# A change to a kernel

A Trainium2 kernel in raw Bass. Each change is traced through the code before it is run; then its result is given, and at the end why.

## The inputs

From the reference program:

~~~python
kernel_name = 'mk_gnn_ffn_d2_gnn_r16_cf9c41'
~~~

The reference program's inputs, by name, type and shape:

~~~text
x: float32 [625, 768]
src: int32 [10000]
dst: int32 [10000]
edge_type_34: int32 [10000]
L0_gnn_W1: float32 [768, 768]
L0_gnn_a_src1: float32 [8, 96]
L0_gnn_a_dst1: float32 [8, 96]
L0_gnn_b1: float32 [768]
L0_gnn_W2: float32 [768, 768]
L0_gnn_a_src2: float32 [1, 768]
L0_gnn_a_dst2: float32 [1, 768]
L0_gnn_b2: float32 [768]
L0_ffn_v_w: float32 [768]
L0_ffn_v_b: float32 []
L0_ffn_gate_w: float32 [768, 8]
L0_ffn_gate_b: float32 [8]
L0_ffn_w1: float32 [8, 768, 192]
L0_ffn_b1: float32 [8, 192]
L0_ffn_w2: float32 [8, 192, 768]
L0_ffn_b2: float32 [8, 768]
L0_ffn_out_w: float32 [2, 768]
L0_ffn_out_b: float32 [768]
L0_ffn_bk_scale: float32 [768]
L1_gnn_W_rel: float32 [34, 768, 768]
L1_gnn_W_root: float32 [768, 768]
L1_gnn_b_rgcn: float32 [768]
L1_gnn_W_gcn: float32 [768, 768]
L1_gnn_b_gcn: float32 [768]
L1_ffn_Wr: float32 [768, 8]
L1_ffn_w1: float32 [8, 768, 192]
L1_ffn_w3: float32 [8, 768, 192]
L1_ffn_w2: float32 [8, 192, 768]
L1_ffn_s1: float32 [768, 192]
L1_ffn_s3: float32 [768, 192]
L1_ffn_s2: float32 [192, 768]
~~~

## The kernel

This version passes the check below. Parts that the changes do not touch are left out, as marked.

~~~python
import concourse.bass as bass
from concourse import mybir
from contextlib import ExitStack, contextmanager
N, D = 625, 768
P = 125
T = N // P
K = D // 128
EDGES = 10000
EP = 125
ET = EDGES // EP
REL = 34
HEADS, HC = 8, D // 8
# ... lines 13 to 16 left out
BC = 25
GT = EDGES // T // 128 + 2
GE = GT * 128
AHEAD = 8
RT = 2
MORE = -(-N // 128) - RT
LIST = 1000
# ... lines 24 to 41 stand in the diff
    ("turn4", [0, 2, 2, 1]), ("relations", [REL + EXTRA, REL, REL + EXTRA, REL]),
    ("messages", [2, 1, 1, 1]), ("gcn_sum", [1, 2, 2, 1]), ("gcn_w", [0, 0, 2, 3]),
# ... lines 44 to 48 left out
ITEMS = [(None, t) for t in range(SH)] + [(e, j) for e in range(NE) for j in range(RT)] + [(MORE_OF, 0)]
OWN = SH + NE * RT + 1
LISTS_AT = [None, None, SH, SH + 1]
RANKS_FROM = SH
# ... lines 53 to 64 left out
def ranked(n):
    k, rest = divmod(n - RANKS_FROM, 2)
    return k if rest == 0 and 0 <= k < NE else None
def at(i, b, per, more=0):
# ... lines 69 to 71 left out
BEFORE, _n = {}, [0, 0, 0, 0]
for _name, _jobs in STAGES:
    BEFORE[_name] = list(_n)
    _n = [a + b for a, b in zip(_n, _jobs)]
# ... lines 76 to 83 stand in the diff
GROUPS2 = [(0, 1), (1, 3), (3, 5)]
TURN4 = [(1, 0), (2, 0), (3, 0), (1, 1), (2, 1)]
STD_BEFORE = {1: 0, 2: 1, 3: 1 + T, 4: 1 + 2 * T}
class Track:
    def __init__(self, eng, own):
        self.eng, self.own, self.n, self.extra = eng, own, 0, None
    def __call__(self, ins):
        ins.then_inc(self.own, 1)
        self.n += 1
# ... lines 93 to 100 stand in the diff
    @contextmanager
    def turns(self, n, signals):
        start = self.n
        with self.eng.Fori(0, n) as i:
            self.extra = i * signals
            yield i
        assert self.n - start == signals, (self.n - start, signals)
        self.extra = None
        self.n = start + signals * n
def build(nc, x, src, dst, etype, w):
    f32, f32r, bf16 = mybir.dt.float32, mybir.dt.float32r, mybir.dt.bfloat16
    i32, u32, i16 = mybir.dt.int32, mybir.dt.uint32, mybir.dt.int16
    ALU, ACT, AX = mybir.AluOpType, mybir.ActivationFunctionType, mybir.AxisListType
# ... lines 114 to 126 left out
    with ctx:
        def sb(name, shape, dt=f32, where=ctx):
            return where.enter_context(nc.sbuf_tensor(name, shape, dt))
        def sem(name):
            return ctx.enter_context(nc.semaphore(name))
        x_res = sb("x_res", [P, T, D])
        xn_all = sb("xn", [128, T, D])
        xn = xn_all[0:P, :, :]
        xT = sb("xT", [128, K, N])
        counts = sb("counts", [P, T, N + REL])
        cnt = counts[:, :, 0:N]
        ident = sb("ident", [128, 128])
        ones = sb("ones", [128, 128])
# ... lines 140 to 146 left out
        t5 = sb("t5", [P, 8, T])
        dinv = sb("dinv", [P, T])
        evw = sb("evw", [EP, ET])
        dstf = sb("dstf", [EP, ET])
        zidx = sb("zidx", [EP, ET], u32)
        iota_all = sb("iota16", [128, T * 128], i16)
        iota16 = iota_all[0:P, :]
        rec = sb("rec", [EP, ET, 4])
# ... lines 155 to 161 stand in the diff
        pos = sb("pos", [P, T, REL + 1])
        poscol = sb("poscol", [P, T])
        more_n = sb("more_n", [1, 2], i32)
        rest_n = more_n[:, 1:2]
# ... lines 166 to 172 left out
        before16, ones16 = sb("before16", [P, P], bf16), sb("ones16", [P, P], bf16)
# ... lines 174 to 176 left out
        PS = ctx.enter_context(nc.psum_tensor("PS", [128, 8 * BANK], f32))
        def slot(q):
            return PS[:, q * 2 * BANK:(q + 1) * 2 * BANK]
        full = [sem(f"slot{q}_full") for q in range(4)]
        free = [sem(f"slot{q}_free") for q in range(4)]
        act_step, dve_step, pool_step = sem("act_step"), sem("dve_step"), sem("pool_step")
        consts_ready = sem("consts_ready")
# ... lines 184 to 190 stand in the diff
        h_ready, cols_ready, r_ready = sem("h_ready"), sem("cols_ready"), sem("r_ready")
        exps_ready, probs_ready, agg_taken = sem("exps_ready"), sem("probs_ready"), sem("agg_taken")
        sums_ready = sem("sums_ready")
        elu_in, elu_exp = sem("elu_in"), sem("elu_exp")
        logits_in, logits_exp = sem("logits_in"), sem("logits_exp")
        deg_ready, deg_sqrt = sem("deg_ready"), sem("deg_sqrt")
# ... lines 197 to 205 left out
        tables_ready = sem("tables_ready")
# ... lines 207 to 230 left out
        begun = sem("begun")
        out_stored = sem("out_stored")
        g = ExitStack()
        with g:
            negm = sb("negm", [P, T, N], f32, g)
# ... lines 236 to 239 left out
            al = sb("al", [P, T, 2, HEADS], f32, g)
            al_low = sb("al_low", [P, T, HEADS], f32, g)
            exp_of_one = sb("exp_of_one", [P, 1], f32, g)
            rcol = [sb(f"rcol{b}", [P, T, 2], f32, g) for b in range(2)]
            smax = sb("smax", [P, 5, T], f32, g)
# ... lines 245 to 248 left out
            smore = sb("smore", [1, 2, MANY], f32, g)
            ran = sb("ran", [P, 3, REL], f32, g)
            gcount = sb("gcount", [P, 2, T], f32, g)
            gmax = sb("gmax", [1, 1], f32, g)
            rel_row = sb("rel_row", [P, 3, REL], f32, g)
            with ExitStack() as edges:
# ... lines 255 to 267 stand in the diff
        with g:
            hT = sb("hT", [128, FK + 2, N], f32, g)
# ... lines 270 to 282 left out
            S = sb("S", [BC, BC + 2, 8], f32, g)
# ... lines 284 to 352 left out
            earlier = sb("earlier", [P, T, N], f32, g)
# ... lines 354 to 370 left out
        def extra_of(eng, m, what, first=0):
# ... lines 372 to 376 left out
        def further_tiles(eng, tile, number=rest_n, most=MANY - EXTRA):
# ... lines 378 to 380 left out
                    tile(m)
        def elu_of(t):
# ... lines 383 to 388 stand in the diff
            sp.dma_start(eint[:, 0, :], src.rearrange("(p j) -> p j", j=ET)).then_inc(ld_edges, 16)
            sp.dma_start(eint[:, 1, :], dst.rearrange("(p j) -> p j", j=ET)).then_inc(ld_edges, 16)
            sp.dma_start(eint[:, 2, :], etype.rearrange("(p j) -> p j", j=ET)).then_inc(ld_edges, 16)
            sp.dma_start(x_res[:, :, :], x.rearrange("(t p) d -> p t d", p=P)).then_inc(ld_x, 16)
# ... lines 393 to 402 left out
            sp.wait_ge(tables_ready, INV_TABLE)
            sp.dma_start(inv_dram.rearrange("(t p r) o -> p t (r o)", p=P, r=REL), inv[:, :, :]).then_inc(inv_stored, 16)
# ... lines 405 to 416 left out
            with sp.If(total > FEW):
                for n in range(FEW, MANY, FEW):
                    rows = min(FEW, MANY - n) * 128
# ... lines 420 to 531 left out
            def load_dynamic2(e, w13_signal, w2e_signal):
# ... lines 533 to 535 left out
                sp.dma_start(w2e[NE % RING][:, :, :], v2[bass.ds(e, 1)].rearrange("e p c d -> p (e c) d")).then_inc(w2e_signal, 16)
# ... lines 537 to 546 left out
            for t in range(T):
                sp.wait_ge(tile_done, t + 1)
                for first, end in ((0, EVEN), (EVEN, P)):
                    sp.dma_start(out[t * P + first:t * P + end, :], x_res[first:end, t, :]).then_inc(out_stored, 16)
            sp.wait_ge(out_stored, 32 * T)
        @block.gpsimd
# ... lines 553 to 558 stand in the diff
            step.do(pool.memset(ident[:, :], 0.0))
            step.do(pool.affine_select(out=ident[:, :], in_=ident[:, :], compare_op=ALU.not_equal, fill=1.0,
                                       base=0, pattern=[[-1, 128]], channel_multiplier=1))
            pool.sem_inc(consts_ready, 1)
# ... lines 563 to 565 left out
            step.do(pool.memset(before[:, :], 1.0))
            step.do(pool.affine_select(out=before[:, :], in_=before[:, :], compare_op=ALU.is_gt, fill=0.0,
# ... lines 568 to 580 stand in the diff
                for n in range(AHEAD):
                    pool.indirect_dma_start(evwb[:, n:n + 1], None, inv_dram,
# ... lines 583 to 585 left out
                pool.wait_ge(evw_loaded, j * (16 * AHEAD) + 16 * AHEAD)
                step(pool.tensor_copy(evw[:, bass.ds(j * AHEAD, AHEAD)], evwb[:, :]))
                pool.wait_ge(rows_loaded, j * (16 * AHEAD) + 16 * AHEAD)
                step.do(pool.tensor_copy(zidx[:, bass.ds(j * AHEAD, AHEAD)], zidxb[:, :]))
            pool.sem_inc(evw_ready, 1)
# ... lines 591 to 597 stand in the diff
                pool.sem_inc(begun, 1)
                for k in range(n):
                    pool.indirect_dma_start(edge_dram, bass.IndirectOffsetOnAxis(ap=idxb2[:, k:k + 1], axis=0), recb[:, k, :], None,
                                            bounds_check=T * GE - 1, oob_is_err=False).then_inc(rec_stored, 16)
            assert EARLY % BATCH == 0
            with step.turns(EARLY // BATCH, 2) as j:
                pool.sem_inc(begun, 1)
                scatter_records(j * BATCH, BATCH)
                pool.wait_ge(rec_stored, j * (16 * BATCH) + 16 * BATCH)
                pool.sem_inc(begun, 1)
            def gather_x(b, k, tiles=RT):
                pool.wait_ge(rows_ready, 2 * k + b + 1)
                pool.sem_inc(begun, 1)
# ... lines 611 to 659 left out
            for i in range(T):
                step(pool.affine_select(out=earlier[:, i, :], in_=earlier[:, i, :], compare_op=ALU.is_gt, fill=0.0,
                                        base=i * P, pattern=[[-1, N]], channel_multiplier=1))
# ... lines 663 to 687 left out
        def _(act):
            step = Track(act, act_step)
            def evict(stage, q, k, dst_ap, src_ap, signal=None):
                act.wait_ge(full[q], BEFORE[stage][q] + k + 1)
                ins = act.activation(dst_ap, src_ap, ACT.Copy)
                step.do(ins)
# ... lines 694 to 714 stand in the diff
            hv = hx[:, :, :].rearrange("p t (h c) -> p t h c", c=HC + 1)
            for t, (q, n) in enumerate(W1_SLOT):
# ... lines 717 to 722 stand in the diff
                for t in range(T):
                    for q, to, bias in ((1, e1[b], al[:, t, 0, bass.ds(h, 1)]), (2, e2[b], al_low[:, t, bass.ds(h, 1)])):
                        if t == 0:
                            act.wait_ge(full[q], h + BEFORE["heads1"][q] + 1)
# ... lines 727 to 731 left out
                    if t < T - 1:
                        ins.then_inc(exps_ready, 1)
                act.sem_inc(exps_ready, 1)
# ... lines 735 to 989 left out
        def _(dve):
            step = Track(dve, dve_step)
            do = step.do
            def tt(o, a, b, op):
                return dve.tensor_tensor(o, a, b, op)
            def ts(o, a, s1, s2, op0, op1=None):
                return dve.tensor_scalar(o, a, s1, s2, op0) if op1 is None else dve.tensor_scalar(o, a, s1, s2, op0, op1)
            def free_slot(q):
                dve.sem_inc(free[q], 1)
# ... lines 999 to 1016 left out
            def norm_tile(n, source, t):
# ... lines 1018 to 1026 left out
                dve.sem_inc(xn_ready, 1)
# ... lines 1028 to 1031 left out
            dve.wait_ge(consts_ready, 1)
            do(dve.tensor_copy(ef[:, :, :], eint[:, :, :]))
            step(dve.tensor_copy(dstf[:, :], ef[:, 1, :]))
# ... lines 1035 to 1091 stand in the diff
            do(dve.scalar_tensor_tensor(pos[:, :, 0:REL], slot(1)[0:P, 0:T * REL].rearrange("p (t r) -> p t r", t=T), 1.0,
                                        pres[:, :, :], ALU.add, ALU.mult))
# ... lines 1094 to 1105 left out
            upto = a
            do(tt(rel_row[:, 2, :], ran[:, upto, :], ran[:, 2, :], ALU.subtract))
            dve.wait_ge(consts_ready, 2)
# ... lines 1109 to 1111 left out
            do(tt(further[:, :, :], further[:, :, :], rel_row[:, 1, :].unsqueeze(1).broadcast_to([P, T, REL]), ALU.mult))
            do(tt(further[:, :, :], further[:, :, :], rel_row[:, 0, :].unsqueeze(1).broadcast_to([P, T, REL]), ALU.add))
# ... lines 1114 to 1136 stand in the diff
                for t in range(T):
                    step(dve.tensor_scalar(inlist[b][:, t, :], iota16[:, 0:RT * 128], poscol[:, t:t + 1], None, ALU.is_equal))
# ... lines 1139 to 1148 left out
            def rows(q, b, n=RT):
                L = slot(q)[:, LIST:LIST + 2 * n].rearrange("p (j c) -> p j c", c=2)
# ... lines 1151 to 1160 stand in the diff
            do(dve.reciprocal(dinv[:, :], dinv[:, :]))
            hv = hx[:, :, :].rearrange("p t (h c) -> p t h c", c=HC + 1)
# ... lines 1163 to 1165 left out
            for t in range(T):
# ... lines 1167 to 1173 left out
                for i in MASKS_WITH.get(t, ()):
                    q, n = MASK_SLOT[i]
                    dve.wait_ge(full[q], BEFORE["mask"][q] + n + 1)
                    do(ts(negm[:, i, :].rearrange("p (t c) -> p t c", c=P), psT(q)[0:P, :, 0:P], 0.0, t5[:, 6, i:i + 1],
                          ALU.is_equal, ALU.mult))
                    free_slot(q)
# ... lines 1180 to 1253 stand in the diff
                o = slot(q)[0:P, c:c + HC + 1]
                dve.wait_ge(full[q], BEFORE["last_sums"][q] + n + 1)
# ... lines 1256 to 1304 left out
            def agg2():
                for i in range(T):
                    q = (3, 0)[i % 2]
                    base = BEFORE["heads2"][q] + (1 if q == 0 else 0)
# ... lines 1309 to 1395 left out
            def spectral_steps():
# ... lines 1397 to 1451 left out
                for d in range(2):
                    X, Y = sol[:, d, 1:, :], sol[:, d, 0:BC, :]
# ... lines 1454 to 1825 left out
        def _(pe):
            def take(stage, q, k):
                n = k + BEFORE[stage][q]
                if not isinstance(n, int) or n > 0:
                    pe.wait_ge(free[q], n)
            def piece(o, c0, n):
                while n:
                    m = min(n, BANK - c0 % BANK)
# ... lines 1834 to 1887 stand in the diff
                take("w1", q, n)
                for k in range(K):
                    for side in range(2):
# ... lines 1891 to 1896 stand in the diff
                    for m in range(T):
# ... lines 1898 to 1908 left out
            def target_rows(stage, b, h, k):
                pe.wait_ge(r_ready, h + 1)
# ... lines 1911 to 2169 left out
            with pe.Else():
# ... lines 2171 to 2175 left out
                ROOTS_FIRST = 1
# ... lines 2177 to 2419 left out
~~~

## The check

Each version is built for the chip and then run in the instruction-level simulator with its race detector on. The run must end, and the outputs must be finite and agree with the reference within bounds. A version can fail by a data race, a semaphore race, a deadlock, NaN or inf, wrong values, a read of memory that it has not written, or a refusal by the build. The simulator fills memory that was never written with NaN and refuses most reads of bytes that still belong to an earlier tile.

## Change 1, to the kernel above

~~~diff
--- before.py
+++ after.py
@@ -24,18 +24,28 @@
 FIRST = REL * RT * 128
 FEW = 4
 ZRING = 11
-CIDX_TABLE, IN_ROW_TABLE, PRES_TABLE, INV_TABLE, ZROW_TABLE, EPLACE_TABLE, MORE_TABLE, EXTRA_TABLE = range(1, 9)
+CIDX_TABLE, GROUP_TABLE, PRES_TABLE, RELC_TABLE, ZROW_TABLE, INV_TABLE, MORE_TABLE, EXTRA_TABLE = range(1, 9)
 EVEN = 120
 EARLY, BATCH = ET - 2 * (REL // 2 - 1), 12
-BARE, MIXED = 1, 5
+PAIR = -(-N // 2)
+PACK = 4096
+UNPACK_BIAS = -0.488
+PK = REL + PAIR
+HOT_REL = T * 128
+HOT_DST = HOT_REL + REL
+HOT_W = HOT_REL + 352
+REGION = 2048
+ROUND = [0, 24, 56, ET]
+FOUR = 4
+assert (PACK - 1) // EP >= max(b - a for a, b in zip(ROUND, ROUND[1:])) and T * PK + PAIR <= REGION
 EXTRA = 2
 MANY = -(-EDGES * MORE // ((RT + MORE - 1) * 128 + 1))
 HALF = D // 2
 BANK = 512
 EPS = 1e-5
 STAGES = [
-    ("edges", [1, 1, 1, 1]), ("turn1", [2, 2, 1, 1]), ("ranks", [0, 1, 1, 0]),
-    ("w1", [3, 2, 0, 0]), ("mask", [0, 0, 3, 2]), ("heads1", [HEADS - 1, HEADS, HEADS, HEADS]),
+    ("rows", [0, 0, 0, 1]), ("turn1", [0, 0, 3, 3]), ("relations_of", [1, 0, 0, 0]), ("ranks", [0, 1, 0, 0]),
+    ("w1", [0, 0, 3, 2]), ("mask", [3, 2, 0, 0]), ("heads1", [HEADS - 1, HEADS, HEADS, HEADS]),
     ("last_sums", [0, 2, 0, 2]), ("turn_w2", [3, 3, 2, 2]), ("heads2", [3, 2, 1, 3]),
     ("turn3", [0, 3, 2, 0]), ("route1", [0, 0, 1, 2]), ("lists", [0, 0, 2, 0]), ("inner1", [6, 6, 0, 0]),
     ("outer1", [2, 1, 1, 1]),
@@ -76,8 +86,8 @@
 GCN_SUM = [(1, 0), (2, 0), (3, 0), (0, 0), (1, 1), (2, 1)]
 GCN_W = [(3, 0), (2, 0), (3, 1), (2, 1), (3, 2)]
 TURN6 = [(0, 0), (1, 0), (0, 1), (1, 1), (2, 0)]
-W1_SLOT = [(0, 0), (1, 0), (0, 1), (1, 1), (0, 2)]
-MASK_SLOT = [(2, 0), (3, 0), (2, 1), (3, 1), (2, 2)]
+W1_SLOT = [(2, 0), (3, 0), (2, 1), (3, 1), (2, 2)]
+MASK_SLOT = [(0, 0), (1, 0), (0, 1), (1, 1), (0, 2)]
 MASKS_WITH = {1: (0, 1), 2: (2, 3), 3: (4,)}
 LAST_SUMS = [(3, 0, BANK), (1, 0, 0), (1, 1, BANK), (3, 1, 0), (3, 1, HC + 1)]
 TARGETS2 = [(1, 0), (2, 0), (1, 1)]
@@ -93,8 +103,6 @@
         return ins
     def sync(self):
         self.eng.wait_ge(self.own, self.n if self.extra is None else self.n + self.extra)
-    def but(self, last):
-        self.eng.wait_ge(self.own, self.n - last if self.extra is None else self.n - last + self.extra)
     def do(self, ins):
         self(ins)
         self.sync()
@@ -155,7 +163,7 @@
         grec = sb("grec", [128, T * GT, 4])
         grow = sb("grow", [128, T * GT], u32)
         eplace = sb("eplace", [EP, ET], u32)
-        in_row = sb("in_row", [EP, T])
+        in_row = sb("in_row", [EP, T], bf16)
         idxb2 = sb("idxb2", [EP, BATCH], u32)
         recb = sb("recb", [EP, BATCH, 4])
         crowded = sb("crowded", [1, 1], i32)
@@ -184,7 +192,8 @@
         ld_edges, ld_x, ld_gate, ld_rows = sem("ld_edges"), sem("ld_x"), sem("ld_gate"), sem("ld_rows")
         ld_w1, ld_w2 = sem("ld_w1"), sem("ld_w2")
         onehots_ready, onehots_used = sem("onehots_ready"), sem("onehots_used")
-        cnt_ready, inv_stored = sem("cnt_ready"), sem("inv_stored")
+        inv_stored = sem("inv_stored")
+        high_ready, region_free, groups_ready = sem("high_ready"), sem("region_free"), sem("groups_ready")
         evw_loaded, evw_ready = sem("evw_loaded"), sem("evw_ready")
         idx_used = sem("idx_used")
         var_ready, std_ready, xn_ready, xT_ready = sem("var_ready"), sem("std_ready"), sem("xn_ready"), sem("xT_ready")
@@ -255,13 +264,16 @@
                 iota34 = sb("iota34", [EP, REL], i16, edges)
                 eint = sb("eint", [EP, 3, ET], i32, edges)
                 ef = sb("ef", [EP, 3, ET], f32, edges)
-                hot_s = [sb(f"hot_s{b}", [EP, N], bf16, edges) for b in range(AHEAD)]
-                hot_dr = [sb(f"hot_dr{b}", [EP, N + REL], bf16, edges) for b in range(AHEAD)]
-                pres = sb("pres", [P, T, REL], f32, edges)
+                iota_tiles = sb("iota_tiles", [128, T * 128], i16, edges)
+                dst_pair = sb("dst_pair", [EP, 2, ET], f32, edges)
+                onehot = sb("onehot", [EP, AHEAD, HOT_W], bf16, edges)
+                pres = sb("pres", [P, T, REL], bf16, edges)
                 before = sb("before", [P, P], f32, edges)
                 zrow = sb("zrow", [P, T, REL], u32, edges)
                 further = sb("further", [P, T, REL], f32, edges)
                 inv = sb("inv", [P, T, REL], f32, edges)
+                limb = [sb(f"limb{n}", [P, T, PAIR], i16, edges) for n in range(3)]
+                rel_high = [sb(f"rel_high{n}", [REL, PAIR], i16, edges) for n in range(3)]
             e1 = [sb(f"e1_{b}", [P, T, N], f32, g) for b in range(2)]
             e2 = [sb(f"e2_{b}", [P, T, N], f32, g) for b in range(2)]
         g = ExitStack()
@@ -383,6 +395,18 @@
             b, t = divmod(t, T - 1)
             return e1[b][:, :, :].rearrange("p t n -> p (t n)")[:, t * D:(t + 1) * D]
         psT = lambda q: slot(q)[:, 0:T * 128].rearrange("p (t c) -> p t c", c=128)
+        def packed(n):
+            first = n % 2 * REGION
+            return PS[0:P, first:first + T * PK].rearrange("p (t c) -> p t c", c=PK)
+        def packed_relations(n):
+            first = n % 2 * REGION + T * PK
+            return PS[0:REL, first:first + PAIR]
+        scratch = e2[1][:, :, :].rearrange("p t n -> p (t n)")
+        in_group, upto_a, upto_b, tmp_g = (scratch[:, n * T * ET:(n + 1) * T * ET].rearrange("p (g j) -> p g j", g=T) for n in range(4))
+        spare = negm[:, :, :].rearrange("p t n -> p (t n)")
+        low_part = spare[:, 0:T * PAIR].rearrange("p (t c) -> p t c", c=PAIR)
+        relc = spare[0:REL, T * PAIR:(T + 2) * PAIR]
+        rel_part = spare[0:REL, (T + 2) * PAIR:(T + 3) * PAIR]
         block = ctx.enter_context(nc.Block())
         @block.sync
         def _(sp):
@@ -553,6 +577,7 @@
         def _(pool):
             step = Track(pool, pool_step)
             step(pool.iota(iota_all[:, :], [[1, T * 128]], base=0, channel_multiplier=0, allow_small_or_imprecise_dtypes=True))
+            step(pool.iota(iota_tiles[:, :], [[P, T], [1, 128]], base=0, channel_multiplier=0, allow_small_or_imprecise_dtypes=True))
             step(pool.iota(iota34[:, :], [[1, REL]], base=0, channel_multiplier=0, allow_small_or_imprecise_dtypes=True))
             step(pool.iota(rev[:, :], [[-1, NE]], base=NE, channel_multiplier=0, allow_small_or_imprecise_dtypes=True))
             step(pool.memset(ones[:, :], 1.0))
@@ -568,13 +593,47 @@
                                        base=0, pattern=[[1, P]], channel_multiplier=-1))
             step(pool.tensor_copy(before16[:, :], before[:, :]))
             step.do(pool.memset(ones16[:, :], 1.0))
+            step.do(pool.memset(xn_all[96:128, :, :], 0.0))
             pool.sem_inc(consts_ready, 1)
             step.do(pool.memset(grec[:, :, :], 0.0))
             step.do(pool.memset(rec[:, :, 3], 0.0))
             pool.sem_inc(cleared, 1)
+            pool.wait_ge(tables_ready, CIDX_TABLE)
+            for n in range(T):
+                step(pool.tensor_scalar(upto_a[:, n, :], dstf[:, :], float(n * P), None, ALU.is_ge))
+            step.sync()
+            step(pool.tensor_tensor(in_group[:, 0:T - 1, :], upto_a[:, 0:T - 1, :], upto_a[:, 1:T, :], ALU.subtract))
+            step.do(pool.tensor_copy(in_group[:, T - 1, :], upto_a[:, T - 1, :]))
+            step.do(pool.tensor_copy(upto_a, in_group))
+            n, ga, gb = 1, upto_a, upto_b
+            while n < ET:
+                step(pool.tensor_copy(gb[:, :, 0:n], ga[:, :, 0:n]))
+                step.do(pool.tensor_tensor(gb[:, :, n:ET], ga[:, :, n:ET], ga[:, :, 0:ET - n], ALU.add))
+                n, ga, gb = 2 * n, gb, ga
+            step.do(pool.tensor_copy(in_row[:, :], ga[:, :, ET - 1]))
+            pool.sem_inc(groups_ready, 1)
+            step(pool.tensor_tensor(ga, ga, in_group, ALU.subtract))
+            step.do(pool.tensor_scalar(gb, in_group, 0.0, None, ALU.mult))
+            for n in range(1, T):
+                step(pool.tensor_scalar(gb[:, n, :], in_group[:, n, :], float(n * P), None, ALU.mult))
+            step.sync()
+            for n in range(1, T):
+                step.do(pool.tensor_tensor(gb[:, 0, :], gb[:, 0, :], gb[:, n, :], ALU.add))
+            step(pool.tensor_tensor(rec[:, :, 2], dstf[:, :], gb[:, 0, :], ALU.subtract))
+            pool.wait_ge(tables_ready, GROUP_TABLE)
+            step.do(pool.tensor_tensor(ga, ga, gcount[:, 0, :].unsqueeze(2).broadcast_to([P, T, ET]), ALU.add))
+            step.do(pool.tensor_scalar(tmp_g, ga, float(GE), 1e6, ALU.is_ge, ALU.mult))
+            step.do(pool.tensor_tensor(ga, ga, tmp_g, ALU.add))
+            for n in range(1, T):
+                step(pool.tensor_scalar(ga[:, n, :], ga[:, n, :], float(n * GE), None, ALU.add))
+            step.sync()
+            step.do(pool.tensor_tensor(ga, ga, in_group, ALU.mult))
+            for n in range(1, T):
+                step.do(pool.tensor_tensor(ga[:, 0, :], ga[:, 0, :], ga[:, n, :], ALU.add))
+            step.do(pool.tensor_copy(eplace[:, :], ga[:, 0, :]))
+            pool.sem_inc(groups_ready, 1)
             pool.wait_ge(inv_stored, 16)
             pool.wait_ge(zrow_stored, 16)
-            pool.wait_ge(tables_ready, CIDX_TABLE)
             with step.turns(ET // AHEAD, 3) as j:
                 step.do(pool.tensor_copy(idxb[:, :, :], cidx[:, :, bass.ds(j * AHEAD, AHEAD)]))
                 pool.sem_inc(begun, 1)
@@ -591,7 +650,6 @@
             step(pool.tensor_copy(rec[:, :, 0], zidx[:, :]))
             step.do(pool.tensor_copy(rec[:, :, 1], evw[:, :]))
             pool.wait_ge(grec_blank, 16)
-            pool.wait_ge(tables_ready, EPLACE_TABLE)
             def scatter_records(first, n):
                 step(pool.tensor_copy(idxb2[:, 0:n], eplace[:, bass.ds(first, n)]))
                 step.do(pool.tensor_copy(recb[:, 0:n, :], rec[:, bass.ds(first, n), :]))
@@ -694,21 +752,24 @@
                 act.sem_inc(free[q], 1)
                 if signal is not None:
                     act.sem_inc(signal, 1)
-            def turn(stage):
-                for k in range(K):
-                    evict(stage, k % 4, k // 4, xT[:, k, :].rearrange("p (t c) -> p t c", c=P), psT(k % 4)[:, :, 0:P], xT_ready)
             def root(ready, k, ap_out, ap_in):
                 act.wait_ge(ready, k)
                 step.do(act.activation(ap_out, ap_in, ACT.Sqrt))
                 act.sem_inc(std_ready, 1)
             def sides(q):
                 return slot(q).rearrange("p (b c) -> p b c", c=BANK)[0:P, :, 0:HALF]
+            def unpack_high(n):
+                act.wait_ge(onehots_used, ROUND[n + 1])
+                step(act.activation(limb[n][:, :, :], packed(n)[:, :, REL:PK], ACT.Copy, bias=UNPACK_BIAS, scale=1.0 / PACK))
+                step.do(act.activation(rel_high[n][:, :], packed_relations(n), ACT.Copy, bias=UNPACK_BIAS, scale=1.0 / PACK))
+                act.sem_inc(high_ready, 1)
+            unpack_high(0)
             root(var_ready, STD_BEFORE[1] + 1, rstd[:, :], t5[:, 0, :])
-            flat = counts[:, :, :].rearrange("p t n -> p (t n)")
-            for q in range(3):
-                evict("edges", q, 0, flat[:, q * 2 * BANK:(q + 1) * 2 * BANK], slot(q)[0:P, :])
-            act.sem_inc(cnt_ready, 1)
-            turn("turn1")
+            unpack_high(1)
+            for k in range(K):
+                q = 2 + k % 2
+                evict("turn1", q, k // 2, xT[:, k, :].rearrange("p (t c) -> p t c", c=P), psT(q)[:, :, 0:P], xT_ready)
+            unpack_high(2)
             act.wait_ge(deg_ready, 1)
             step.do(act.activation(dinv[:, :], t5[:, 7, :], ACT.Sqrt))
             act.sem_inc(deg_sqrt, 1)
@@ -717,6 +778,7 @@
                 evict("w1", q, n, hv[:, t, :, 0:HC].rearrange("p (b h) c -> p b h c", b=2),
                       sides(q).rearrange("p b (h c) -> p b h c", c=HC), h_ready)
             step.do(act.activation(exp_of_one[:, :], ones[0:P, 0:1], ACT.Exp))
+            act.wait_ge(groups_ready, 2)
             def exps1(b, h):
                 if not isinstance(h, int) or h >= 2:
                     act.wait_ge(full[3], h + BEFORE["heads1"][3])
@@ -1035,57 +1097,82 @@
             step(dve.scalar_tensor_tensor(cidx[:, 1, :], ef[:, 0, :], float(REL), ef[:, 2, :], ALU.mult, ALU.add))
             do(dve.scalar_tensor_tensor(cidx[:, 0, :], ef[:, 1, :], float(REL), ef[:, 2, :], ALU.mult, ALU.add))
             dve.sem_inc(tables_ready, 1)
-            def onehots(j, b, first):
-                if not first:
-                    dve.wait_ge(onehots_used, j + b - AHEAD + 1)
-                dve.tensor_scalar(hot_s[b][:, :], iota16[:, 0:N], ef[:, 0, bass.ds(j + b, 1)], None, ALU.is_equal)
-                dve.tensor_scalar(hot_dr[b][:, 0:N], iota16[:, 0:N], ef[:, 1, bass.ds(j + b, 1)], None, ALU.is_equal)
-                dve.tensor_scalar(hot_dr[b][:, N:N + REL], iota34[:, :], ef[:, 2, bass.ds(j + b, 1)], None,
-                                  ALU.is_equal).then_inc(onehots_ready, 1)
-            for b in range(AHEAD):
-                onehots(0, b, True)
-            with dve.Fori(1, 1 + BARE) as i:
-                for b in range(AHEAD):
-                    onehots(i * AHEAD, b, False)
-            dve.wait_ge(ld_x, 16)
-            do(dve.memset(xn_all[96:128, :, :], 0.0))
+            step(ts(dst_pair[:, 1, :], ef[:, 1, :], float(PAIR), None, ALU.is_ge))
+            step.sync()
+            step(dve.scalar_tensor_tensor(dst_pair[:, 0, :], dst_pair[:, 1, :], float(-PAIR), ef[:, 1, :], ALU.mult, ALU.add))
+            step.sync()
+            do(ts(dst_pair[:, 1, :], dst_pair[:, 1, :], float(PACK - 1), 1.0, ALU.mult, ALU.add))
+            def onehots(j):
+                b = j % AHEAD
+                if b % FOUR == 0:
+                    if j >= AHEAD:
+                        dve.wait_ge(onehots_used, j + FOUR - AHEAD)
+                    tt(onehot[:, b:b + FOUR, HOT_REL:HOT_DST], iota34[:, :].unsqueeze(1).broadcast_to([EP, FOUR, REL]),
+                       ef[:, 2, j:j + FOUR].unsqueeze(2).broadcast_to([EP, FOUR, REL]), ALU.is_equal)
+                dve.tensor_scalar(onehot[:, b, 0:HOT_REL], iota_tiles[0:EP, :], ef[:, 0, j:j + 1], None, ALU.is_equal)
+                dve.tensor_scalar(onehot[:, b, HOT_DST:HOT_DST + PAIR], iota16[:, 0:PAIR], dst_pair[:, 0, j:j + 1], dst_pair[:, 1, j:j + 1],
+                                  ALU.is_equal, ALU.mult).then_inc(onehots_ready, 1)
+            def unpack_steps(n):
+                v, rv = packed(n), packed_relations(n)
+                lows, relations = counts[:, :, 0:PAIR], counts[:, :, N:N + REL]
+                if n == 2:
+                    dve.wait_ge(high_ready, 3)
+                    do(tt(relations, relations, v[:, :, 0:REL], ALU.add))
+                    yield
+                dve.wait_ge(high_ready, n + 1)
+                step(dve.scalar_tensor_tensor(lows if n == 0 else low_part, limb[n][:, :, :], float(-PACK), v[:, :, REL:PK], ALU.mult, ALU.add))
+                yield
+                step(dve.scalar_tensor_tensor(relc[:, 0:PAIR] if n == 0 else rel_part, rel_high[n][:, :], float(-PACK), rv, ALU.mult, ALU.add))
+                if n == 0:
+                    step.do(dve.tensor_copy(relations, v[:, :, 0:REL]))
+                    dve.sem_inc(region_free, 1)
+                    return
+                yield
+                if n == 1:
+                    step(tt(relations, relations, v[:, :, 0:REL], ALU.add))
+                    step(tt(rel_high[0][:, :], rel_high[0][:, :], rel_high[1][:, :], ALU.add))
+                else:
+                    step(tt(relc[:, PAIR:2 * PAIR], rel_high[0][:, :], rel_high[2][:, :], ALU.add))
+                step.sync()
+                dve.sem_inc(region_free, 1)
+                yield
+                step(tt(lows, lows, low_part, ALU.add))
+                step(tt(relc[:, 0:PAIR], relc[:, 0:PAIR], rel_part, ALU.add))
+                yield
+                if n == 1:
+                    step(tt(limb[0][:, :, :], limb[0][:, :, :], limb[1][:, :, :], ALU.add))
+                else:
+                    step(tt(counts[:, :, PAIR:N], limb[0][:, :, 0:N - PAIR], limb[2][:, :, 0:N - PAIR], ALU.add))
+                step.sync()
+            NORM_FROM = 30
+            unpack0, unpack1 = unpack_steps(0), unpack_steps(1)
             first_norm = norm_steps(1, x_res)
-            for j in range((1 + BARE) * AHEAD, (1 + BARE + MIXED) * AHEAD):
-                onehots(j - j % AHEAD, j % AHEAD, False)
-                if j % 2:
+            for j in range(ET):
+                onehots(j)
+                if j == NORM_FROM:
+                    dve.wait_ge(ld_x, 16)
+                    dve.wait_ge(consts_ready, 2)
+                if j >= NORM_FROM and j % 2:
                     next(first_norm, None)
-            for _ in first_norm:
+                if j == ET - 2 * K + AHEAD - 1:
+                    dve.wait_ge(full[3], BEFORE["rows"][3] + 1)
+                    do(dve.tensor_copy(gcount[:, :, :], slot(3)[0:P, 0:2 * BANK].rearrange("p (b c) -> p b c", c=BANK)[:, :, 0:T]))
+                    free_slot(3)
+                    dve.sem_inc(tables_ready, 1)
+                if j in range(ROUND[1] + AHEAD, ROUND[1] + AHEAD + 8, 2):
+                    next(unpack0, None)
+                if j in range(ROUND[2] + AHEAD + 2, ET, 2):
+                    next(unpack1, None)
+            for _ in unpack1:
                 pass
-            with dve.Fori(1 + BARE + MIXED, ET // AHEAD) as i:
-                for b in range(AHEAD):
-                    onehots(i * AHEAD, b, False)
-            scratch = e2[1][:, :, :].rearrange("p t n -> p (t n)")
-            in_group, upto_a, upto_b, tmp_g = (scratch[:, n * T * ET:(n + 1) * T * ET].rearrange("p (g j) -> p g j", g=T) for n in range(4))
-            for n in range(T):
-                do(ts(in_group[:, n, :], dstf[:, :], float(n * P), None, ALU.is_ge))
-                do(dve.scalar_tensor_tensor(in_group[:, n, :], dstf[:, :], float((n + 1) * P), in_group[:, n, :], ALU.is_lt, ALU.mult))
-            do(dve.tensor_copy(upto_a, in_group))
-            n, ga, gb = 1, upto_a, upto_b
-            while n < ET:
-                step(dve.tensor_copy(gb[:, :, 0:n], ga[:, :, 0:n]))
-                do(tt(gb[:, :, n:ET], ga[:, :, n:ET], ga[:, :, 0:ET - n], ALU.add))
-                n, ga, gb = 2 * n, gb, ga
-            do(dve.tensor_copy(in_row[:, :], ga[:, :, ET - 1]))
-            dve.sem_inc(tables_ready, 1)
-            dve.wait_ge(full[3], BEFORE["edges"][3] + 1)
-            flat = counts[:, :, :].rearrange("p t n -> p (t n)")
-            rest = T * (N + REL) - 6 * BANK
-            do(dve.tensor_copy(flat[:, 6 * BANK:T * (N + REL)], slot(3)[0:P, 0:rest]))
-            dve.sem_inc(cnt_ready, 1)
-            step(ts(inv[:, :, :].rearrange("p t r -> p (t r)"), slot(3)[0:P, rest:rest + T * REL], 1.0, None, ALU.max))
-            do(dve.tensor_reduce(t5[:, 7, :], slot(3)[0:P, rest:rest + T * REL].rearrange("p (t r) -> p t r", r=REL), AX.X, ALU.add))
-            free_slot(3)
-            do(ts(t5[:, 7, :], t5[:, 7, :], 1.0, None, ALU.add))
-            dve.sem_inc(deg_ready, 1)
-            dve.wait_ge(cnt_ready, 2)
+            do(dve.tensor_reduce(gmax[:, :], gcount[0:1, 1, :], AX.X, ALU.max))
+            do(dve.tensor_copy(crowded[:, :], gmax[:, :]))
+            unpack2 = unpack_steps(2)
+            next(unpack2)
             do(ts(pres[:, :, :], counts[:, :, N:N + REL], 1.0, None, ALU.min))
             dve.sem_inc(tables_ready, 1)
-            do(dve.reciprocal(inv[:, :, :], inv[:, :, :]))
+            for _ in unpack2:
+                pass
             dve.sem_inc(tables_ready, 1)
             dve.wait_ge(full[1], BEFORE["ranks"][1] + 1)
             do(dve.memset(pos[:, :, REL:REL + 1], 0.0))
@@ -1114,23 +1201,18 @@
             do(tt(further[:, :, :], further[:, :, :], pos[:, :, 0:REL], ALU.add))
             do(ts(zrow[:, :, :], further[:, :, :], 0.0, None, ALU.max))
             dve.sem_inc(tables_ready, 1)
-            dve.wait_ge(full[2], BEFORE["ranks"][2] + 1)
-            do(dve.tensor_copy(gcount[:, :, :], slot(2)[0:P, 0:2 * BANK].rearrange("p (b c) -> p b c", c=BANK)[:, :, 0:T]))
-            free_slot(2)
-            do(dve.tensor_reduce(gmax[:, :], gcount[0:1, 1, :], AX.X, ALU.max))
-            do(dve.tensor_copy(crowded[:, :], gmax[:, :]))
-            do(tt(ga, ga, in_group, ALU.subtract))
-            do(tt(ga, ga, gcount[:, 0, :].unsqueeze(2).broadcast_to([P, T, ET]), ALU.add))
-            do(ts(tmp_g, ga, float(GE), 1e6, ALU.is_ge, ALU.mult))
-            do(tt(ga, ga, tmp_g, ALU.add))
-            for n in range(1, T):
-                do(ts(ga[:, n, :], ga[:, n, :], float(n * GE), None, ALU.add))
-            do(tt(ga, ga, in_group, ALU.mult))
-            do(dve.tensor_reduce(tmp_g[:, 0, :], ga.rearrange("p g j -> p j g"), AX.X, ALU.add))
-            do(dve.tensor_copy(eplace[:, :], tmp_g[:, 0, :]))
-            do(dve.tensor_copy(rec[:, :, 2], dstf[:, :]))
-            for n in range(1, T):
-                do(dve.scalar_tensor_tensor(rec[:, :, 2], in_group[:, n, :], float(-n * P), rec[:, :, 2], ALU.mult, ALU.add))
+            dve.wait_ge(full[0], BEFORE["relations_of"][0] + 1)
+            of_target = slot(0)[0:P, 0:T * REL]
+            step(ts(inv[:, :, :].rearrange("p t r -> p (t r)"), of_target, 1.0, None, ALU.max))
+            do(dve.tensor_reduce(t5[:, 7, :], of_target.rearrange("p (t r) -> p t r", r=REL), AX.X, ALU.add))
+            free_slot(0)
+            step(dve.reciprocal(inv[:, :, :], inv[:, :, :]))
+            do(ts(t5[:, 7, :], t5[:, 7, :], 1.0, None, ALU.add))
+            dve.sem_inc(deg_ready, 1)
+            dve.sem_inc(tables_ready, 1)
+            step(dve.tensor_copy(more_n[:, 0:1], ran[0:1, upto, REL - 1:REL]))
+            do(ts(smore[:, 0, 0:1], ran[0:1, upto, REL - 1:REL], float(-EXTRA), 0.0, ALU.add, ALU.max))
+            do(dve.tensor_copy(rest_n[:, :], smore[:, 0, 0:1]))
             dve.sem_inc(tables_ready, 1)
             def in_list(r, b):
                 do(dve.tensor_copy(poscol[:, :], pos[:, :, bass.ds(r, 1)].rearrange("p t o -> p (t o)")))
@@ -1151,10 +1233,6 @@
                 do(dve.tensor_copy(node[:, 0:n], L[:, :, 0]))
                 do(dve.scalar_tensor_tensor(xrow[:, b, 0:n], L[:, :, 1], 128.0, node[:, 0:n], ALU.mult, ALU.add))
                 dve.sem_inc(rows_ready, 1)
-            step(dve.tensor_copy(more_n[:, 0:1], ran[0:1, upto, REL - 1:REL]))
-            do(ts(smore[:, 0, 0:1], ran[0:1, upto, REL - 1:REL], float(-EXTRA), 0.0, ALU.add, ALU.max))
-            do(dve.tensor_copy(rest_n[:, :], smore[:, 0, 0:1]))
-            dve.sem_inc(tables_ready, 1)
             do(ts(t5[:, 6, :], t5[:, 7, :], 1.0, -2e30, ALU.is_gt, ALU.mult))
             do(ts(t5[:, 6, :], t5[:, 6, :], 1e30, None, ALU.add))
             dve.wait_ge(deg_sqrt, 1)
@@ -1180,74 +1258,54 @@
             do(ts(al_low[:, :, :], al[:, :, 0, :], 0.2, None, ALU.mult))
             def maxima(b, h, q, k):
                 dve.wait_ge(full[q], k)
+                dve.sem_inc(begun, 1)
                 for i in range(T):
                     step(dve.tensor_tensor_reduce(e1[b][:, i, :].rearrange("p (t c) -> p t c", c=P),
                                                   negm[:, i, :].rearrange("p (t c) -> p t c", c=P), psT(q)[0:P, :, 0:P],
                                                   1.0, -3e38, ALU.add, ALU.max, smax[:, 0, i:i + 1]))
                 step.sync()
                 free_slot(q)
-            def shift_steps(b, h):
-                target = al[:, :, 1, h]
-                step(tt(smax[:, 1, :], smax[:, 0, :], target, ALU.add))
-                yield
-                step.but(1)
-                step(dve.scalar_tensor_tensor(smax[:, 2, :], smax[:, 1, :], 0.2, smax[:, 1, :], ALU.mult, ALU.max))
-                yield
-                step.but(1)
+                target = al[:, :, 1, bass.ds(h, 1)].rearrange("p t o -> p (t o)")
+                do(tt(smax[:, 1, :], smax[:, 0, :], target, ALU.add))
+                do(dve.scalar_tensor_tensor(smax[:, 2, :], smax[:, 1, :], 0.2, smax[:, 1, :], ALU.mult, ALU.max))
                 step(tt(rcol[b][:, :, 0], target, smax[:, 2, :], ALU.subtract))
-                dve.scalar_tensor_tensor(rcol[b][:, :, 1], target, 0.2, smax[:, 2, :], ALU.mult, ALU.subtract).then_inc(r_ready, 1)
-            def shift(b, h):
-                for _ in shift_steps(b, h):
-                    step.sync()
+                do(dve.scalar_tensor_tensor(rcol[b][:, :, 1], target, 0.2, smax[:, 2, :], ALU.mult, ALU.subtract))
+                dve.sem_inc(r_ready, 1)
+            def weigh(b, h):
+                for t in range(T):
+                    if isinstance(h, int):
+                        dve.wait_ge(exps_ready, h * T + t + 1)
+                    do(tt(e2[b][:, t, :], e1[b][:, t, :], e2[b][:, t, :], ALU.max))
+                    do(dve.scalar_tensor_tensor(e2[b][:, t, :], e2[b][:, t, :], 1.0, cnt[:, t, :], ALU.min, ALU.mult))
+                dve.sem_inc(probs_ready, 1)
             def head_out(b):
                 return slot(3)[0:P, b * BANK:b * BANK + T * (HC + 1)].rearrange("p (t c) -> p t c", c=HC + 1)
-            def head_sum_steps(b, h):
+            def head_sums(b, h):
                 dve.wait_ge(full[3], h + BEFORE["heads1"][3] + 2)
-                step(ts(smax[:, 3 + b, :], head_out(b)[:, :, HC], 1e-16, None, ALU.add))
-                yield
-                step.but(1)
-                dve.reciprocal(smax[:, 3 + b, :], smax[:, 3 + b, :]).then_inc(sums_ready, 1)
-            def larger(b, h, t):
-                dve.wait_ge(exps_ready, h * T + t + 1)
-                step(tt(e2[b][:, t, :], e1[b][:, t, :], e2[b][:, t, :], ALU.max))
-            def counted(b, t):
-                return dve.scalar_tensor_tensor(e2[b][:, t, :], e2[b][:, t, :], 1.0, cnt[:, t, :], ALU.min, ALU.mult)
-            def head(b, h):
-                shifts = shift_steps(1 - b, h + 1) if 0 < h < HEADS - 1 else iter(())
-                sums = head_sum_steps(b, h - 2) if h >= 2 else iter(())
-                next(shifts, None)
-                larger(b, h, 0)
-                next(shifts, None)
-                larger(b, h, 1)
-                next(shifts, None)
-                step.but(1)
-                step(counted(b, 0))
-                next(sums, None)
-                larger(b, h, 2)
-                next(sums, None)
-                step.but(1)
-                step(counted(b, 1))
-                for t in range(2, T):
-                    if t + 1 < T:
-                        larger(b, h, t + 1)
-                    step.but(1)
-                    if t + 1 < T:
-                        step(counted(b, t))
-                    else:
-                        counted(b, t).then_inc(probs_ready, 1)
-                if h + 2 < HEADS:
+                do(ts(smax[:, 3 + b, :], head_out(b)[:, :, HC], 1e-16, None, ALU.add))
+                do(dve.reciprocal(smax[:, 3 + b, :], smax[:, 3 + b, :]))
+                dve.sem_inc(sums_ready, 1)
+            def head(b, h, more):
+                if not isinstance(h, int):
+                    dve.wait_ge(exps_ready, h * T + T)
+                weigh(b, h)
+                if not (isinstance(h, int) and h == 0):
+                    head_sums(1 - b, h - 1)
+                if more:
                     maxima(b, h + 2, 0, h + 2 + BEFORE["heads1"][0])
+            HEAD_STEPS = 2 * T + T + 4 + 2
             dve.wait_ge(xT_ready, K)
             dve.wait_ge(inv_stored, 16)
             dve.wait_ge(zrow_stored, 16)
             maxima(0, 0, 3, BEFORE["heads1"][3] + 1)
-            shift(0, 0)
             maxima(1, 1, 0, BEFORE["heads1"][0] + 1)
-            shift(1, 1)
-            for h in range(HEADS):
-                head(h % 2, h)
-            for _ in head_sum_steps(0, HEADS - 2):
-                step.sync()
+            for b in range(2):
+                head(b, b, True)
+            with step.turns(HEADS // 2 - 2, 2 * HEAD_STEPS) as i:
+                for b in range(2):
+                    head(b, i * 2 + 2 + b, True)
+            for b in range(2):
+                head(b, HEADS - 2 + b, False)
             dve.wait_ge(agg_taken, HEADS - 1)
             def last_sum(t):
                 q, n, c = LAST_SUMS[t]
@@ -1834,54 +1892,65 @@
                     yield o, c0, m
                     c0, o, n = c0 + m, o + m, n - m
             pe.wait_ge(consts_ready, 1)
-            def count(b, start):
+            def count(b, n, start):
+                first = n % 2 * REGION
                 for i in range(T):
-                    for o, c, m in piece(0, i * (N + REL), N + REL):
-                        pe.matmul(PS[0:P, c:c + m], hot_s[b][:, i * P:(i + 1) * P], hot_dr[b][:, o:o + m],
+                    for o, c, m in piece(0, first + i * PK, PK):
+                        pe.matmul(PS[:, c:c + m], onehot[:, b, i * 128:(i + 1) * 128], onehot[:, b, HOT_REL + o:HOT_REL + o + m],
                                   start=start and c % BANK == 0, stop=False, skip_group_check=True)
-                for i in range(T):
-                    c = T * (N + REL) + i * REL
-                    last = pe.matmul(PS[0:P, c:c + REL], hot_dr[b][:, i * P:(i + 1) * P], hot_dr[b][:, N:N + REL],
-                                     start=False, stop=False, skip_group_check=True)
-                return last
-            for b in range(AHEAD):
-                pe.wait_ge(onehots_ready, b + 1)
-                count(b, b == 0).then_inc(onehots_used, 1)
-            with pe.Fori(1, ET // AHEAD) as i:
-                for b in range(AHEAD):
-                    pe.wait_ge(onehots_ready, i * AHEAD + b + 1)
-                    count(b, False).then_inc(onehots_used, 1)
-            pe.wait_ge(onehots_used, ET)
-            for q in range(4):
-                pe.sem_inc(full[q], 1)
-            def turn(stage, source, ready):
-                ready()
-                for k in range(K):
-                    take(stage, k % 4, k // 4)
+                return pe.matmul(PS[:, first + T * PK:first + REGION], onehot[:, b, HOT_REL:HOT_REL + 128], onehot[:, b, HOT_DST:HOT_DST + PAIR],
+                                 start=False, stop=False, skip_group_check=True)
+            def count_chunk(j, n):
+                pe.wait_ge(onehots_ready, j + 1)
+                count(j % AHEAD, n, j == ROUND[n]).then_inc(onehots_used, 1)
+            for n in range(2):
+                for j in range(ROUND[n], ROUND[n] + AHEAD):
+                    count_chunk(j, n)
+                with pe.Fori(ROUND[n] // AHEAD + 1, ROUND[n + 1] // AHEAD) as i:
+                    for b in range(AHEAD):
+                        pe.wait_ge(onehots_ready, i * AHEAD + b + 1)
+                        count(b, n, False).then_inc(onehots_used, 1)
+            pe.wait_ge(region_free, 1)
+            pe.wait_ge(consts_ready, 2)
+            for j in range(ROUND[2], ET):
+                count_chunk(j, 2)
+                k = j - (ET - 2 * K)
+                if k == 0:
+                    pe.wait_ge(region_free, 2)
+                    pe.wait_ge(groups_ready, 1)
+                    take("rows", 3, 0)
+                    pe.matmul(slot(3)[0:P, 0:T], before16[:, :], in_row[:, :], start=True, stop=True)
+                    pe.matmul(slot(3)[0:P, BANK:BANK + T], ones16[:, :], in_row[:, :], start=True, stop=True).then_inc(full[3], 1)
+                    pe.wait_ge(xn_ready, T)
+                if k >= 0 and k % 2 == 0:
+                    k //= 2
+                    take("turn1", 2 + k % 2, k // 2)
                     for t in range(T):
-                        mm = pe.transpose(psT(k % 4)[:, t, 0:P], source[:, t, k * 128:(k + 1) * 128], ident[0:P, 0:P])
-                    mm.then_inc(full[k % 4], 1)
+                        mm = pe.transpose(psT(2 + k % 2)[:, t, 0:P], xn[:, t, k * 128:(k + 1) * 128], ident[0:P, 0:P])
+                    mm.then_inc(full[2 + k % 2], 1)
             def spread(q, column):
                 for t in range(T):
                     mm = pe.matmul(psT(q)[0:P, t, 0:P], column(t).broadcast_to([P, P]), ident[0:P, 0:P],
                                    start=True, stop=True)
                 mm.then_inc(full[q], 1)
-            turn("turn1", xn, lambda: pe.wait_ge(xn_ready, T))
-            pe.wait_ge(cnt_ready, 2)
-            pe.wait_ge(tables_ready, PRES_TABLE)
-            pe.wait_ge(consts_ready, 2)
-            take("ranks", 1, 0)
-            for i in range(T):
-                for t in range(i + 1):
-                    pe.matmul(slot(1)[0:P, i * REL:(i + 1) * REL], before[:, :] if t == i else ones[0:P, 0:P], pres[:, t, :],
-                              start=(t == 0), stop=(t == i))
-            pe.wait_ge(tables_ready, IN_ROW_TABLE)
-            take("ranks", 2, 0)
-            pe.matmul(slot(2)[0:P, 0:T], before[:, :], in_row[:, :], start=True, stop=True)
-            pe.matmul(slot(2)[0:P, BANK:BANK + T], ones[0:P, 0:P], in_row[:, :], start=True, stop=True).then_inc(full[2], 1)
-            for t in range(T):
-                mm = pe.matmul(slot(1)[0:P, BANK:BANK + REL], ones[0:P, 0:P], pres[:, t, :], start=(t == 0), stop=(t == T - 1))
-            mm.then_inc(full[1], 1)
+            def relations_of_targets():
+                pe.wait_ge(tables_ready, RELC_TABLE)
+                pe.wait_ge(region_free, 3)
+                take("relations_of", 0, 0)
+                for t in range(T):
+                    mm = pe.transpose(slot(0)[0:P, t * REL:(t + 1) * REL], relc[:, t * P:(t + 1) * P], ident[0:REL, 0:REL])
+                mm.then_inc(full[0], 1)
+            def source_ranks():
+                pe.wait_ge(tables_ready, PRES_TABLE)
+                pe.wait_ge(region_free, 3)
+                take("ranks", 1, 0)
+                for i in range(T):
+                    for t in range(i + 1):
+                        pe.matmul(slot(1)[0:P, i * REL:(i + 1) * REL], before16[:, :] if t == i else ones16[:, :], pres[:, t, :],
+                                  start=(t == 0), stop=(t == i))
+                for t in range(T):
+                    mm = pe.matmul(slot(1)[0:P, BANK:BANK + REL], ones16[:, :], pres[:, t, :], start=(t == 0), stop=(t == T - 1))
+                mm.then_inc(full[1], 1)
             pe.wait_ge(ld_w1, 16)
             pe.wait_ge(xT_ready, XT_TURNED[1])
             for t, (q, n) in enumerate(W1_SLOT):
@@ -1891,6 +1960,10 @@
                         mm = pe.matmul(slot(q)[0:P, side * BANK:side * BANK + HALF], xT[:, k, t * P:(t + 1) * P],
                                        gw[0][:, k, side * HALF:(side + 1) * HALF], start=(k == 0), stop=(k == K - 1))
                 mm.then_inc(full[q], 1)
+                if t == 0:
+                    source_ranks()
+                if t == 1:
+                    relations_of_targets()
                 for i in MASKS_WITH.get(t, ()):
                     q, n = MASK_SLOT[i]
                     take("mask", q, n)
~~~

### Trace

1. Hunks in order.
- Constants: table numbers 1..8 renamed; packing sizes (PAIR 313, PK 347, REGION 2048, ROUND 0/24/56/80); STAGES for slots 0..3.
- W1_SLOT and MASK_SLOT swap slot pairs; `but` goes.
- `in_row` bf16; `cnt_ready` goes; `high_ready`, `region_free`, `groups_ready` come.
- Edge-scope tensors: `iota_tiles`, `dst_pair`, `onehot`, `limb`, `rel_high`; `pres` bf16.
- Views: `packed`, `packed_relations`, scratch in `e2[1]`, spare in `negm`.
- Pool: `iota_tiles`, the `xn_all` memset, group ranks, `rec` column 2, `eplace`.
- ACT: `unpack_high` three times, turn1 on slots 2 and 3, a wait on `groups_ready`.
- DVE: static onehots, unpack generators, gcount, relation sums, moved `more_n`, heads in a loop.
- PE: three counting rounds, rows and turn1 inside round 2, ranks and relations inside w1.

2. Do the table numbers match? DVE increments after cidx (1), gcount (2), pres (3), the end of unpack2 (4), zrow (5), inv (6), `rest_n` (7). Those are CIDX, GROUP, PRES, RELC, ZROW, INV, MORE. EXTRA stays 8.

3. Does packing keep every count? `dst_pair[:, 1]` becomes 1 or 4096, both exact in bf16. A round has at most 32 chunks of 125 edges, so a half is at most 4000. The largest packed value, 4000*4096, is below 2^24. Unpacking gives high + low/4096 - 0.488; low from 0 to 4000 places the fraction from -0.488 to +0.489, which rounds to high under round to nearest. Low is then `v - 4096*high`, exact. The assertion (32 >= 32, 1735+313 <= 2048) holds with equality.

4. PSUM layout. A region is four banks. Tile pieces start at 0, 347, 694, 1041, 1388, cut at 512, 1024, 1536. The first write in each bank therefore has `c % BANK == 0` and carries `start` at chunks 0, 24 and 56. The relation block 1735:2048 lies in bank 3, after its start at 1536, so it overwrites cleared bits and then adds, as the Trainium skill's PSUM page states. All outputs name 128 partitions. Weights read `onehot` columns 0:640 and 640:768; moving operands end at 987. All are written; 987:992 is never read.

5. Onehot ring. At j=8 DVE waits for used >= 4, enough for slots 0..3. At j=76 it waits for 72, covering chunks 68..71. The relation columns for four chunks are issued before the ready increment on the last tensor_scalar; that page calls the DVE queue strict FIFO. `iota_tiles` precedes the Pool sync before `consts_ready` 1.

6. Region reuse. ACT unpacks 0 after used 24, and DVE waits `high_ready` 1 at j=32. At j=34 it syncs and frees region 0. PE waits for this before chunk 56. Region 1 is chunks 24..55: eight static, then Fori(4,7). DVE handles it from j=66: low part at 66, relation part at 68, then sync and `region_free` 2 at j=70. PE waits for 2 before rows or transposes touch banks 4..7, after chunk 68. Of PE, DVE reaches j=70 needing only used >= 64 (j=68). No cycle.

7. Can rows and turn1 lock? PE waits `groups_ready` 1; Pool needs only tables 1 for it. PE then posts full[3]=1. DVE at j=75 waits for that, copies gcount and frees slot 3; PE's take for turn1 slot 3 needs free[3] >= 1. The remaining question is `pe.wait_ge(xn_ready, T)` after chunk 68: DVE cannot pass j=76 until chunk 71 is used. The normalisation must thus finish in the odd j 31..75, 23 `next` calls. The old code made 20 calls and then drained the generator; the new one has no drain. The yields in `norm_steps` are left out, so this cannot be counted. The std root on ACT comes after unpack_high(0), needing only used 24, so that wait ends.

8. ACT order: turn1 evictions use full[2] 1..3 and full[3] 2..4, matching BEFORE. Then unpack_high(2) waits for 80; PE's last transposes are at j=78, k=5. ACT waits `deg_ready`, which needs relations_of at PE t=1. For their slots PE's first two w1 outputs need only the turn1 frees (3 and 4), and ACT's unpack_high(2) stands before its `deg_ready` wait, so likely no cycle. Masks need free[0] and free[1] at 1: slot 0 is freed after the reduce; slot 1's release is in left-out DVE lines.

9. Unpack dataflow. n=0 writes lows, relc low and relations. n=1 adds them, and adds limb[1] and rel_high[1] into the first copies. n=2 writes `counts[:, :, 313:625]` from limb 0 plus limb 2, and relc's high half. Each round's reuse of low_part follows a sync. relc is 626 wide; the transposes read 625. Spare use ends at 2504 of 3125 floats, and relc is read by PE before the masks write `negm`, ordered by DVE's full[0] wait.

10. Pool arithmetic. Seven doublings reach 80; in_row is at most 80, exact in bf16. ga minus in_group is the exclusive rank, and `rec[:, :, 2]` is dst minus 125*group. Each dependent step is followed by `do` or `sync`. Scratch uses 1600 floats of `e2[1]`; ACT waits `groups_ready` 2 before exps write there. The memset of xn_all 96:128 could overwrite normalised rows, but DVE waits `consts_ready` 2 at j=30, before the first norm step. Operands are SBUF only, legal for Pool.

11. Heads. Steps per head: weigh 10, sums 2, maxima 5+4, total 21 = HEAD_STEPS. Loop i=0,1 covers h 2..5; static heads cover 0,1 and 6,7. Sums cover 0..6, seven as before. At h=1 the wait is full[3] >= 8: six before heads1, maxima 0, aggregate 0. rcol[b] for h+2 is written after exps of h were waited for, and those required PE's rows from rcol[b]. Sums come one head earlier; `smax[:, 3+b]` is guarded by slot 3's later fill, with ACT and PE lines left out. `begun` is incremented by DVE too; no printed wait reads it.

12. Space. Old onehots and pres took 10000+10544+680 = 21224 bytes; the new set takes 15872+1280+640+340+9390+1878 = 29400. Growth is about 8 KiB in the edge scope; the total cannot be formed.

13. No printed line leads to a fault. The riskiest new access is region 0 rewritten from chunk 56, closed by `pe.wait_ge(region_free, 1)` behind DVE's sync and ACT's high_ready. Remaining doubts are the norm step count against j=75, the space total and the hidden heads lines. The forecast is that the version passes.

Verdict before the run: it passes the check (chance of passing: 76 in 100).

### Result

The version passed the check.

## Why change 1 passed

A near version failed with a data race:

~~~text
PsumBankConflict: PSUM bank conflict (core 0): DVE READ(PS) and the earlier PE WRITE(PS) both use PSUM bank 2, partitions 0-31, and nothing orders them: the earlier instruction is PE instruction #766 and engine DVE is only synchronized with PE instructions through #752.
Prior Instruction I-8306 :  PE Matmult out=[dt.float32@PS_set+1058:[[4096, 125], [1, 34]]] in=[dt.bfloat16@pres_set:[[170, 125], [1, 34]], dt.bfloat16@ones16_set:[[125, 125], [1, 125]]] start_tensor_calc=True stop_tensor_calc=False tile_size=(128, 128) tile_position=(0, 0) 
[cut]
~~~

From that version to this one:

~~~diff
--- before.py
+++ after.py
@@ -1943,4 +1943,5 @@
             def source_ranks():
                 pe.wait_ge(tables_ready, PRES_TABLE)
+                pe.wait_ge(region_free, 3)
                 take("ranks", 1, 0)
                 for i in range(T):
~~~

The easiest place to break is the reuse of region 0 for the ranks. `packed(2)` and `packed_relations(2)` together cover `PS` columns 0 to 2047, and slot 1, which `source_ranks` writes, starts at 1024. DVE raises `PRES_TABLE` after the first `next(unpack2)`. It then still reads `v[:, :, REL:PK]` and `rv`, and only after `step.sync()` raises `region_free` to 3. `take("ranks", 1, 0)` does not help: BEFORE for slot 1 is 0, so it waits for nothing. `pe.wait_ge(region_free, 3)` in `source_ranks` is what holds the matmuls back.

The near version differs only by that line. Its message names a PE matmul of `ones16` with `pres` writing `PS_set+1058`, which is 1024+34: the block i=1, t=0. A DVE read of bank 2 is not ordered with it. The printed part of the message names no DVE instruction; likely it is the low-part read of the remaining `unpack2` steps, whose tiles 2 to 4 touch columns 1024 to 1535. The same wait in `relations_of_targets` comes later, at t == 1.

The deciding rule stands in the message and in the skill's PSUM page: accesses by two engines to one bank and quadrant must be ordered. The page adds that the chip raises `PSUM_COLLISION` when they overlap. The near version on a chip: not run.

The trace in hindsight. The forecast was right, but step 13 put the main risk at chunk 56 and `region_free` 1. The reuse that the near version breaks, slot 1 after `PRES_TABLE`, was never tested: step 9 follows the n=2 dataflow and step 8 looks for cycles only, and neither mentions `region_free` 3. Steps 4, 6 and 9 supply the layout and reads from which it follows. Step 7 rested on left-out `norm_steps`, step 8 on slot 1's release, step 11 on ACT and PE lines, step 12 on an incomplete total. The pass settles these for the simulator and the build. Step 7 also left open that `unpack_high(1)` stands behind the ACT root, so `var_ready` must come in the 18 calls up to j=65; the pass settles that too.

To carry over. When a change packs new data into PSUM banks that a later stage reuses, check for each first reuse that its wait follows the last read of those banks, not just the signal that its operands are ready, and compute whether the slot's own wait is empty.
